# Transformer layer: biased self-attention, masked cross-attention and a four-bit-rounded feed-forward

A Trainium2 kernel in Tile, and a series of changes to it. Each change is traced through the code, then its result is given.

The setup splits each attention weight matrix into a high and a low part through staging tiles that rotate over nine entries, and builds the relative-position bias with eight matmuls against a flip matrix. Ten `Weight` objects then round the feed-forward weights to four-bit values and transpose them, and 32 `Group` objects of two batches each run norms, projections, two attentions and the feed-forward. The steps of these objects are put in one event list, sorted by time, and issued in that order inside `tc.manual_schedule()`. TensorE fills eight one-bank PSUM tags, ScalarE and VectorE evacuate them, GpSimd does part of the elementwise work in SBUF, and head tensors pass through DRAM tiles. The framework derives the semaphores from reads and writes of tiles, and a tile takes a slot of its tag at its first write and gives it back after its last access.

## The inputs

The reference program's inputs, by name, type and shape:

~~~text
x: float32 [64, 128, 256]
ctx_1024: float32 [64, 128, 256]
mask_BxSxS2_ik1: int32 [64, 128, 128]
L0_attn_W_attn: float32 [256, 768]
L0_attn_b_attn: float32 [768]
L0_attn_W_proj: float32 [256, 256]
L0_attn_b_proj: float32 [256]
L0_attn_bias_table: float32 [32, 16]
L0_xattn_Wq: float32 [256, 256]
L0_xattn_Wk: float32 [256, 256]
L0_xattn_Wv: float32 [256, 256]
L0_xattn_Wo: float32 [256, 256]
L0_ffn_w_gate: float32 [704, 256]
L0_ffn_w_up: float32 [704, 256]
L0_ffn_w_down: float32 [256, 704]
~~~

## The kernel

This version passes the check below.

~~~python
import math
from contextlib import ExitStack
import concourse.bass as bass
import concourse.tile as tile
from concourse import mybir
from concourse.masks import make_identity
from concourse._compat import with_exitstack
F32 = mybir.dt.float32
F32R = mybir.dt.float32r
BF16 = mybir.dt.bfloat16
F16 = mybir.dt.float16
I32 = mybir.dt.int32
AF = mybir.ActivationFunctionType
ALU = mybir.AluOpType
AX = mybir.AxisListType
P = 128
NB, T, C = 64, 128, 256
H, DK = 16, 16
NBUCKET = 32
FF = 704
QB = 16
GB = 2
GT = GB * T
NG = NB // GB
HB = 4
NEG = -(2.0**100)
EPS = 1e-5
BELOW_ONE = 1.0 - 2.0**-24
ROUND_C = 1.5 * 2.0**22
EXP_BITS = 0x7F800000
WB = 88
NKD = 6
ET = mybir.EngineType
LIFT = 3.96875
QKI = {"aq": False, "ak": False, "ck": True, "cq": True}
YP = False
MAN = True
REC = None
PERIOD = 1e9
TIMES = None
BANK = {
    "a.tp": "f1", "d.tp": "f1", "f.tp": "f1", "aq": "pm", "ak": "pm", "ck": "pm", "cq": "pm", "av": "pm", "cv": "pm",
    "sa0": "sa0", "sa1": "sa1", "sa2": "sa0", "sa3": "sa1", "sb0": "sb0", "sb1": "sb1", "sb2": "sb0", "sb3": "sb1",
    "y0": "yp", "y1": "yp", "w": "f0", "g": "f0", "u": "f1", "t0": "f0", "t1": "f1", "dn": "f0",
}
BUFS = {
    "hf": 2, "am": 2, "rc": 2, "xn": 1, "st": 1, "lna": 1, "lnd": 1, "lnf": 1, "xT": 2, "xTf": 1, "parts": 2, "rest": 1,
    "dd": 8, "neg": 2, "junk": 2, "two": 2, "twoT": 2, "pr": 2, "ph": 3, "pl": 3, "rden": 2, "y": 2, "yT": 1, "xg": 5,
    "cg": 1, "mg": 1, "nm": 2, "hT": 1, "hE": 1, "ln": 2,
}
BANKSET = ("f0", "f1", "sa0", "sa1", "sb0", "sb1", "yp", "pm")
RDP = "xh"
BANKS = {}
CUR = [None]
NV = 2
NROW = 6 * DK
NST = 4
@with_exitstack
def kernel_body(
    ctx: ExitStack,
    tc: tile.TileContext,
    x, cx, mask, wq1, wk1, wv1, bq1, bk1, bv1, wp1, bp1, table, onehot, flip,
    wq2, wk2, wv2, wo2, w_gate, w_up, w_down, out,
):
    nc = tc.nc
    PSUM = bass.MemoryType.PSUM
    DRAM = bass.MemoryType.DRAM
    const = ctx.enter_context(tc.tile_pool(name="const", bufs=1))
    psum = ctx.enter_context(tc.tile_pool(name="psum", bufs=1, space=PSUM))
    io = ctx.enter_context(tc.tile_pool(name="io", bufs=2))
    act = ctx.enter_context(tc.tile_pool(name="act", bufs=2))
    att = ctx.enter_context(tc.tile_pool(name="att", bufs=2))
    ff = ctx.enter_context(tc.tile_pool(name="ff", bufs=1))
    small = ctx.enter_context(tc.tile_pool(name="small", bufs=4))
    dram = ctx.enter_context(tc.tile_pool(name="dram", bufs=4, space=DRAM))
    def bank(use, name):
        return psum.tile([P, 512], F32, tag=BANKS.get(CUR[0], BANK.get(use, use)), name=name)
    def mm_tile(name):
        return bank("pm", name)
    ident = const.tile([P, P], F32, name="ident")
    make_identity(nc, ident)
    ident_b = const.tile([P, P], BF16, name="ident_b")
    nc.vector.tensor_copy(ident_b, ident)
    ident_r = const.tile([P, P], F32R, name="ident_r")
    nc.vector.tensor_copy(ident_r, ident)
    nident_b = const.tile([P, P], BF16, name="nident_b")
    nc.vector.tensor_scalar(nident_b, ident, -1.0, None, ALU.mult)
    lift = const.tile([P, 1], F32, name="lift")
    nc.vector.memset(lift, LIFT)
    mhalf = const.tile([P, GB], F32, name="mhalf")
    nc.vector.memset(mhalf, -0.5)
    def split(dst_h, dst_l, src):
        nc.scalar.copy(dst_h, src)
        nc.vector.tensor_tensor(dst_l, src, dst_h.bitcast(F32), ALU.subtract)
    stages = [(ff, "hf"), (act, "lnd"), (ff, "xn"), (act, "lnf"), (ff, "st"), (act, "rest"), (ff, "hf"), (att, "pr"), (att, "pr")]
    staged = [0]
    def stage(shape, name):
        pool, tag = stages[staged[0] % len(stages)]
        staged[0] += 1
        return pool.tile(shape, F32, tag=tag, bufs=BUFS[tag], name=name)
    def load_w(src, name, scale=None):
        st = stage([P, 2, C], f"{name}_st")
        nc.sync.dma_start(st, src.rearrange("(c p) n -> p c n", p=P))
        if scale is not None:
            nc.vector.tensor_scalar(st, st, scale, None, ALU.mult)
        w = const.tile([P, 2, 2, C], F32R, name=name)
        split(w[:, 0], w[:, 1], st)
        return w
    def load_rows(pool, src, name, **kw):
        t = pool.tile([P, src.shape[1]], F32, name=name, **kw)
        nc.sync.dma_start(t, src.to_broadcast([P, src.shape[1]]))
        return t
    def load_flat(src, name):
        t = const.tile(list(src.shape), F32, name=name)
        nc.sync.dma_start(t, src)
        return t
    bq1_sb, bk1_sb = load_flat(bq1, "bq1_sb"), load_flat(bk1, "bk1_sb")
    nc.vector.tensor_scalar(bq1_sb, bq1_sb, 1.0 / math.sqrt(DK), None, ALU.mult)
    bias_q = const.tile([P, H, T], BF16, name="bias_q")
    bias_k = const.tile([P, 2, H, T], F32R, name="bias_k")
    wgu = const.tile([P, 2, 2, 2, FF], F32R, name="wgu")
    wd = const.tile([P, 2, NKD, C], F32R, name="wd")
    bvp = const.tile([P, C], F32, name="bvp")
    qst, kst = [], []
    for i in range(NST):
        qst.append(const.tile([P, H, T], BF16, name=f"qst{i}"))
        kst.append(const.tile([P, H, T], BF16, name=f"kst{i}"))
    pick = const.tile([P, 2 * H], BF16, name="pick")
    nc.gpsimd.memset(pick, 0.0)
    nc.vector.tensor_copy(pick[NROW:], ident[NROW:, NROW:])
    for a in range(2):
        sel = pick[NROW:, a * H : (a + 1) * H].unsqueeze(2).to_broadcast([2 * H, H, T])
        if a == 0:
            nc.vector.tensor_copy(kst[0][NROW:], sel)
        else:
            nc.vector.tensor_tensor(kst[0][NROW:], kst[0][NROW:], sel, ALU.add)
    for i in range(1, NST):
        nc.sync.dma_start(kst[i][NROW:], kst[0][NROW:])
    vt = {}
    for kind in "ac":
        vt[kind] = [const.tile([P, GB, H, 3 * DK + 1], BF16, name=f"v_{kind}{i}") for i in range(NV)]
        for t in vt[kind]:
            nc.gpsimd.memset(t[:, :, :, 3 * DK :], 1.0)
    class Fp4:
        def __init__(self, src, rows, n, nm, half=False, exact=False):
            self.src, self.rows, self.n, self.nm, self.exact = src, rows, n, nm, exact
            self.f = 0.5 if half else 1.0
        def blk(self, ap):
            return ap.rearrange("p (b k) -> p b k", k=QB)
        def bcast(self, ap):
            return ap.unsqueeze(2).to_broadcast([self.rows, self.n // QB, QB])
        PARTS = [("am", i) for i in range(4)] + [("xn", 0)] + [("rd", i) for i in range(3)] + [("ml", 0), ("ml", 1)]
        def part(self, n, i):
            nm, nb, rows = self.nm, self.n // QB, self.rows
            if (n, i) == ("am", 0):
                self.am = small.tile([P, FF // QB], F32, tag="am" + nm[0].replace("w", "x"), bufs=BUFS["am"], name=f"am_{nm}")[:rows, :nb]
                nc.vector.tensor_reduce(self.am, self.blk(self.src), AX.X, ALU.max, apply_absolute_value=True)
            elif n == "am":
                if i == 1:
                    nc.vector.tensor_scalar(self.am, self.am, self.f / 6.0, 1e-12, ALU.mult, ALU.max)
                elif i == 2:
                    self.rc = small.tile([P, FF // QB], F32, tag="rc" + nm[0].replace("w", "x"), bufs=BUFS["rc"], name=f"rc_{nm}")[:rows, :nb]
                    nc.vector.reciprocal(self.rc, self.am)
                elif not self.exact:
                    nc.vector.tensor_scalar(self.rc, self.rc, self.f * BELOW_ONE, None, ALU.mult)
            elif n == "xn":
                self.xn = ff.tile([P, FF], F32, tag="xn", bufs=BUFS["xn"], name=f"xn_{nm}")[:rows, : self.n]
                if self.exact:
                    nc.vector.tensor_tensor(self.blk(self.xn), self.blk(self.src), self.bcast(self.rc), ALU.mult)
                    nc.vector.tensor_scalar(self.xn, self.xn, BELOW_ONE, None, ALU.mult)
                    nc.vector.tensor_scalar(self.xn.bitcast(I32), self.xn.bitcast(I32), 1, None, ALU.bitwise_or)
                else:
                    nc.gpsimd.tensor_tensor(self.blk(self.xn), self.blk(self.src), self.bcast(self.rc), ALU.mult)
            elif n == "rd":
                if i == 0:
                    self.st = ff.tile([P, FF], F32, tag="st", bufs=BUFS["st"], name=f"st_{nm}")[:rows, : self.n]
                    nc.vector.tensor_scalar(self.st.bitcast(I32), self.xn.bitcast(I32), EXP_BITS, None, ALU.bitwise_and)
                elif i == 1:
                    nc.vector.tensor_scalar(self.st, self.st, 1.0, ROUND_C, ALU.max, ALU.mult)
                else:
                    (nc.gpsimd if nm[0] in RDP else nc.vector).tensor_tensor(self.xn, self.xn, self.st, ALU.add)
            elif i == 0:
                nc.gpsimd.tensor_tensor(self.xn, self.xn, self.st, ALU.subtract)
            else:
                nc.gpsimd.tensor_tensor(self.blk(self.src), self.blk(self.xn), self.bcast(self.am), ALU.mult)
        def all(self):
            for n, i in self.PARTS:
                self.part(n, i)
    def dense(dst, lhs, rhs, nk=2, first=True, last=True):
        n = 0
        for i in range(nk):
            for a, b in ((0, 0), (0, 1), (1, 0)):
                nc.tensor.matmul(dst, lhs(a, i), rhs(b, i), start=(first and n == 0), stop=(last and n == 3 * nk - 1), skip_group_check=True)
                n += 1
    class Norm:
        def __init__(self, g, kind, ps):
            self.g, self.kind, self.nm, self.ps = g, kind, f"{kind}{g.gi}", ps
        def stats(self):
            src = self.g.xg
            st = small.tile([P, GB, 6], F32, tag="bn", bufs=BUFS["ln"], name=f"bn_{self.nm}")
            self.mv = small.tile([P, GB, 2], F32, tag="mv" + self.kind, bufs=BUFS["ln"], name=f"mv_{self.nm}")
            self.rs = small.tile([P, GB], F32, tag="rs" + self.kind, bufs=BUFS["ln"], name=f"rs_{self.nm}")
            for b in range(GB):
                nc.vector.bn_stats(st[:, b], src[:, b])
            self.st = st
        def moments(self):
            for b in range(GB):
                nc.vector.bn_aggr(self.mv[:, b], self.st[:, b])
        def variance(self):
            nc.vector.tensor_scalar(self.rs, self.mv[:, :, 1], EPS, None, ALU.add)
        def power(self):
            nc.gpsimd.tensor_tensor(self.rs, self.rs, mhalf, ALU.pow)
        def shift(self):
            self.sh = small.tile([P, GB], F32, tag="sh" + self.kind, bufs=BUFS["ln"], name=f"sh_{self.nm}")
            nc.vector.scalar_tensor_tensor(self.sh, self.mv[:, :, 0], -1.0, self.rs, ALU.mult, ALU.mult)
        def scale(self):
            tag = "ln" + self.kind
            self.ln = act.tile([P, GB, C], F32, tag=tag, bufs=BUFS[tag], name=f"ln_{self.nm}")
            for b in range(GB):
                nc.scalar.activation(
                    self.ln[:, b], self.g.xg[:, b], AF.Identity, bias=self.sh[:, b : b + 1], scale=self.rs[:, b : b + 1]
                )
        def turn(self):
            self.tp = bank(self.ps, f"tp_{self.nm}").rearrange("p (c t) -> p c t", c=2)
            for b in range(GB):
                for c in range(2):
                    nc.tensor.transpose(self.tp[:, c, b * T : (b + 1) * T], self.ln[:, b, c * P : (c + 1) * P], ident)
        def high(self):
            tag = "xTf" if self.kind == "f" else "xT"
            self.T = act.tile([P, 2, 2, GT], F32R, tag=tag, bufs=BUFS[tag], name=f"xT_{self.nm}")
            nc.scalar.copy(self.T[:, 0], self.tp)
        def low(self):
            nc.vector.tensor_tensor(self.T[:, 1], self.tp, self.T[:, 0].bitcast(F32), ALU.subtract)
        def steps(self, first="bn ag ep pow sh ln tp hi lo"):
            k = self.kind
            fs = dict(bn=self.stats, ag=self.moments, ep=self.variance, pow=self.power, sh=self.shift, ln=self.scale, tp=self.turn, hi=self.high, lo=self.low)
            return [(f"{k}.{n}", fs[n]) for n in first.split()]
    class Heads:
        def __init__(self, g, kind, srcT, w, bias=None):
            self.g, self.kind, self.nm, self.srcT, self.w, self.bias = g, kind, f"{kind}{g.gi}", srcT, w, bias
            self.order = (2, 1, 0) if kind[1] == "k" else (0, 1, 2)
        def product(self):
            self.pp = bank(self.kind, f"pp_{self.nm}").rearrange("p (b t k) -> p b t k", b=GB, t=2)
            srcT = self.srcT()
            for t in range(2):
                dense(
                    self.pp[:, :, t],
                    lambda a, i: self.w[:, a, i, t * P : (t + 1) * P],
                    lambda a, i: srcT[:, a, i].rearrange("p (b k) -> p b k", b=GB),
                    first=(t == 0),
                    last=not QKI[self.kind],
                )
        def flat(self, i):
            return self.parts[:, :, self.order[i]].rearrange("p b t k -> p b (t k)")
        def part(self, i):
            if i == 0:
                self.parts = act.tile([P, GB, 3, 2, T], BF16, tag="parts", bufs=BUFS["parts"], name=f"parts_{self.nm}")
            if self.bias is None:
                nc.scalar.copy(self.flat(i), self.pp.rearrange("p b t k -> p b (t k)"))
            else:
                for t in range(2):
                    nc.scalar.activation(
                        self.parts[:, :, self.order[i], t], self.pp[:, :, t], AF.Identity, bias=self.bias[:, t : t + 1]
                    )
        def take(self, i):
            nc.tensor.matmul(
                self.pp.rearrange("p b t k -> p b (t k)"), nident_b, self.flat(i),
                start=False, stop=(i == 1), skip_group_check=True,
            )
        def rest(self):
            self.r = act.tile([P, GB, 2, T], F32, tag="rest", bufs=BUFS["rest"], name=f"rest_{self.nm}")
            if self.bias is None:
                nc.vector.tensor_tensor(
                    self.r.rearrange("p b t k -> p b (t k)"), self.pp.rearrange("p b t k -> p b (t k)"), self.flat(0), ALU.subtract
                )
            else:
                for t in range(2):
                    nc.vector.scalar_tensor_tensor(
                        self.r[:, :, t], self.pp[:, :, t], self.bias[:, t : t + 1],
                        self.parts[:, :, self.order[0], t], ALU.add, ALU.subtract,
                    )
        def mid(self):
            nc.scalar.copy(self.flat(1), self.r.rearrange("p b t k -> p b (t k)"))
        def low(self):
            nc.gpsimd.tensor_tensor(self.flat(2), self.r.rearrange("p b t k -> p b (t k)"), self.flat(1), ALU.subtract)
        def store(self, b):
            if b == 0:
                self.dd = dram.tile([GB, 3, C, T], BF16, tag="dd", bufs=BUFS["dd"], name=f"dd_{self.nm}")
            nc.sync.dma_start(
                self.dd[b].rearrange("a (t p) k -> p (a t) k", p=P), self.parts[:, b].rearrange("p a t k -> p (a t) k")
            )
        def steps(self):
            if QKI[self.kind]:
                fs = [("mm", self.product), ("p0", lambda: self.part(0)), ("n1", lambda: self.take(0)),
                      ("p1", lambda: self.part(1)), ("n2", lambda: self.take(1)), ("p2", lambda: self.part(2))]
            else:
                fs = [("mm", self.product), ("p0", lambda: self.part(0)), ("r", self.rest), ("p1", self.mid), ("p2", self.low)]
            fs += [("st0", lambda: self.store(0)), ("st1", lambda: self.store(1))]
            return [(f"{self.kind}.{n}", f) for n, f in fs]
    class Values:
        def __init__(self, g, kind, srcT, w):
            self.g, self.kind, self.nm, self.srcT, self.w = g, kind, f"{kind}{g.gi}", srcT, w
            self.v = vt[kind[0]][g.gi % NV]
        def product(self):
            self.vp = bank(self.kind, f"vp_{self.nm}").rearrange("p (b n) -> p b n", b=GB)
            srcT = self.srcT()
            for b in range(GB):
                dense(
                    self.vp[:, b], lambda a, i: srcT[:, a, i, b * T : (b + 1) * T], lambda a, i: self.w[:, a, i],
                    first=(b == 0), last=False,
                )
        def part(self, i):
            nc.scalar.copy(self.v[:, :, :, i * DK : (i + 1) * DK], self.vp.rearrange("p b (h d) -> p b h d", d=DK))
        def take(self, i):
            for b in range(GB):
                nc.tensor.matmul(
                    self.vp[:, b], nident_b, self.v[:, b, :, i * DK : (i + 1) * DK],
                    start=False, stop=(i == 1 and b == GB - 1), skip_group_check=True,
                )
        def steps(self):
            fs = [("mm", self.product), ("p0", lambda: self.part(0)), ("n1", lambda: self.take(0)),
                  ("p1", lambda: self.part(1)), ("n2", lambda: self.take(1)), ("p2", lambda: self.part(2))]
            return [(f"{self.kind}.{n}", f) for n, f in fs]
    class Attention:
        def __init__(self, g, kind, b):
            self.g, self.kind, self.b, self.nm = g, kind, b, f"{kind}{g.gi}_{b}"
            self.pr, self.ph, self.pl, self.yb, self.y, self.yo, self.rden = {}, {}, {}, {}, {}, {}, {}
        def load(self, which):
            slot = count[which] % NST
            count[which] += 1
            src = self.g.heads[self.kind + which].dd[self.b].rearrange("a (d h) k -> (a d) (h k)", h=H)
            if which == "q":
                st = self.q = qst[slot]
            else:
                st = self.k = kst[slot]
            row = 0
            for n in (3, 2, 1):
                dst = st[row : row + n * DK].rearrange("r h k -> r (h k)")
                nc.sync.dma_start(dst, src[: n * DK] if which == "q" else src[(3 - n) * DK :])
                row += n * DK
        def scores(self, g):
            self.sa = bank(f"sa{g}", f"sa_{self.nm}_{g}").rearrange("p (r k) -> p r k", r=HB)
            for r in range(HB):
                h = g * HB + r
                nc.tensor.matmul(
                    self.sa[:, r], self.q[:NROW, h], self.k[:NROW, h], start=(r == 0),
                    stop=(r == HB - 1), skip_group_check=True,
                )
            self.sas = getattr(self, "sas", {})
            self.sas[g] = self.sa
        def maxima(self, g):
            if g == 0:
                self.neg = small.tile([P, H], F32, tag="neg", bufs=BUFS["neg"], name=f"neg_{self.nm}")
            sa = self.sas[g]
            for r in range(HB):
                h = g * HB + r
                junk = att.tile([P, T], BF16, tag="junk", bufs=BUFS["junk"], name=f"junk_{self.nm}_{h}")
                nc.vector.tensor_tensor_reduce(
                    junk, sa[:, r], bias_q[:, h] if self.kind == "a" else self.g.mask[:, self.b], op0=ALU.add, op1=ALU.max,
                    scale=1.0, scalar=NEG, accum_out=self.neg[:, h : h + 1],
                )
        def two_parts(self):
            self.two = small.tile([P, 2, H], BF16, tag="two", bufs=BUFS["two"], name=f"two_{self.nm}")
            nc.vector.tensor_scalar(self.two[:, 0], self.neg, -1.0, None, ALU.mult)
        def two_low(self):
            nc.vector.scalar_tensor_tensor(self.two[:, 1], self.neg, -1.0, self.two[:, 0], ALU.mult, ALU.subtract)
        def turn_max(self):
            self.tm = self.sas[H // HB - 1].rearrange("p r k -> p (r k)").bitcast(BF16)[: 2 * H, :P]
            nc.tensor.transpose(self.tm, self.two.rearrange("p a h -> p (a h)"), ident_b)
        def copy_max(self):
            self.twoT = small.tile([2 * H, P], BF16, tag="twoT", bufs=BUFS["twoT"], name=f"twoT_{self.nm}")
            nc.scalar.copy(self.twoT, self.tm)
        def spread_max(self):
            nc.sync.dma_start(self.q[NROW:], self.twoT.unsqueeze(1).to_broadcast([2 * H, H, T]))
        def scores_t(self, g):
            self.sb = getattr(self, "sb", {})
            sb = self.sb[g] = bank(f"sb{g}", f"sb_{self.nm}_{g}").rearrange("p (r k) -> p r k", r=HB)
            hs = slice(g * HB, (g + 1) * HB)
            for r in range(HB):
                h = g * HB + r
                nc.tensor.matmul(sb[:, r], self.k[:, h], self.q[:, h], start=(r == 0), stop=False, skip_group_check=True)
            if self.kind == "a":
                for a in range(2):
                    nc.tensor.matmul(sb, ident_r, bias_k[:, a, hs], start=False, stop=(a == 1), skip_group_check=True)
            else:
                nc.tensor.matmul(
                    sb, self.g.mask[:, self.b], ident_b.unsqueeze(1).to_broadcast([P, HB, T]),
                    start=False, stop=True, skip_group_check=True,
                )
        def exponent(self, g):
            self.pr[g] = att.tile([P, HB, T], F32, tag="pr", bufs=BUFS["pr"], name=f"pr_{self.nm}_{g}")
            nc.scalar.activation(self.pr[g], self.sb[g], AF.Exp, bias=lift)
        def high(self, g):
            self.ph[g] = att.tile([P, HB, T], F16, tag="ph", bufs=BUFS["ph"], name=f"ph_{self.nm}_{g}")
            nc.scalar.copy(self.ph[g], self.pr[g])
        def low(self, g):
            self.pl[g] = att.tile([P, HB, T], F16, tag="pl", bufs=BUFS["pl"], name=f"pl_{self.nm}_{g}")
            nc.gpsimd.tensor_tensor(self.pl[g], self.pr[g], self.ph[g], ALU.subtract)
        def sums(self, o):
            HH = H // 2
            self.yb[o] = bank(f"y{o}", f"yp_{self.nm}_{o}")
            y = self.y[o] = self.yb[o][:, : HH * (3 * DK + 1)].rearrange("p (h n) -> p h n", h=HH)
            n = 0
            for g in (2 * o, 2 * o + 1):
                for r in range(HB):
                    h = g * HB + r
                    for p in (self.ph[g], self.pl[g]):
                        nc.tensor.matmul(
                            y[:, h - o * HH], p[:, r], self.g.vals[self.kind].v[:, self.b, h],
                            start=(n == 0), stop=(n == 2 * HH - 1), skip_group_check=True,
                        )
                        n += 1
        def weigh(self, o):
            HH = H // 2
            rden = small.tile([P, HH], F32, tag="rden", bufs=BUFS["rden"], name=f"rden_{self.nm}_{o}")
            nc.vector.reciprocal(rden, self.y[o][:, :, 3 * DK])
            self.yo[o] = att.tile([P, HH, DK], F32, tag="y", bufs=BUFS["y"], name=f"y_{self.nm}_{o}")
            nc.vector.tensor_reduce(
                self.yo[o], self.y[o][:, :, : 3 * DK].rearrange("p h (c d) -> p h d c", c=3), AX.X, ALU.add
            )
            self.rden[o] = rden
        def over_sum(self, o):
            rden = self.rden[o]
            HH = H // 2
            (nc.gpsimd if YP else nc.vector).tensor_tensor(self.yo[o], self.yo[o], rden.unsqueeze(2).to_broadcast([P, HH, DK]), ALU.mult)
        def turn(self, o):
            nc.tensor.transpose(self.yb[o][:, :P], self.yo[o].rearrange("p h d -> p (h d)"), ident)
        def turn_high(self, o):
            if o == 0:
                self.yT = att.tile([P, 2, 2, T], F32R, tag="yT", bufs=BUFS["yT"], name=f"yT_{self.nm}")
            nc.scalar.copy(self.yT[:, 0, o], self.yb[o][:, :P])
        def turn_low(self, o):
            nc.vector.tensor_tensor(self.yT[:, 1, o], self.yb[o][:, :P], self.yT[:, 0, o].bitcast(F32), ALU.subtract)
        def project(self):
            w = wp1_sb if self.kind == "a" else wo2_sb
            self.po = self.yb[1][:, C : 2 * C]
            dense(self.po, lambda a, i: self.yT[:, a, i], lambda a, i: w[:, a, i])
        def add(self):
            x = self.g.xg[:, self.b]
            nc.vector.tensor_tensor(x, self.po, x, ALU.add)
        def steps(self):
            fs = [("lq", lambda: self.load("q")), ("lk", lambda: self.load("k"))]
            for g in range(H // HB):
                fs += [(f"sa{g}", lambda g=g: self.scores(g)), (f"mx{g}", lambda g=g: self.maxima(g))]
            fs += [("tw0", self.two_parts), ("tw1", self.two_low), ("tm", self.turn_max), ("tw", self.copy_max), ("bc", self.spread_max)]
            for g in range(H // HB):
                fs += [(f"sb{g}", lambda g=g: self.scores_t(g)), (f"ex{g}", lambda g=g: self.exponent(g)),
                       (f"ph{g}", lambda g=g: self.high(g)), (f"pl{g}", lambda g=g: self.low(g))]
            for o in range(2):
                fs += [(f"av{o}", lambda o=o: self.sums(o)), (f"cb{o}", lambda o=o: self.weigh(o)), (f"cm{o}", lambda o=o: self.over_sum(o)),
                       (f"yt{o}", lambda o=o: self.turn(o)), (f"yh{o}", lambda o=o: self.turn_high(o)),
                       (f"yl{o}", lambda o=o: self.turn_low(o))]
            fs += [("po", self.project), ("ad", self.add)]
            return [(f"{self.kind}{self.b}.{n}", f) for n, f in fs]
    class Feed:
        def __init__(self, g, b):
            self.g, self.b, self.nm = g, b, f"{g.gi}_{b}"
            self.gp, self.up = {}, {}
        def mat(self, half, m):
            bk = bank("gu"[m], f"{'gu'[m]}p{self.nm}_{half}")[:, : FF // 2]
            (self.gp, self.up)[m][half] = bk
            nn = slice(half * (FF // 2), (half + 1) * (FF // 2))
            xT = self.g.norms["f"].T
            dense(bk, lambda a, i: xT[:, a, i, self.b * T : (self.b + 1) * T], lambda a, i: wgu[:, a, i, m, nn])
        def gate(self, half):
            if half == 0:
                self.hf = ff.tile([P, FF], F32, tag="hf", bufs=BUFS["hf"], name=f"hf{self.nm}")
                self.q = Fp4(self.hf, P, FF, f"h{self.nm}", half=True)
            nn = slice(half * (FF // 2), (half + 1) * (FF // 2))
            nc.scalar.activation(self.hf[:, nn], self.gp[half], AF.Tanh, scale=0.5)
        def gated(self, half):
            nn = slice(half * (FF // 2), (half + 1) * (FF // 2))
            nc.vector.scalar_tensor_tensor(self.hf[:, nn], self.hf[:, nn], 1.0, self.gp[half], ALU.add, ALU.mult)
        def both(self, half):
            nn = slice(half * (FF // 2), (half + 1) * (FF // 2))
            nc.vector.tensor_tensor(self.hf[:, nn], self.up[half], self.hf[:, nn], ALU.mult)
        def turn(self, part):
            k0, k1 = ((0, 4), (4, NKD))[part]
            self.tp = getattr(self, "tp", {})
            tp = self.tp[part] = bank(f"t{part}", f"ht{self.nm}_{part}")
            for kt in range(k0, k1):
                kn = min(P, FF - kt * P)
                nc.tensor.transpose(tp[:kn, (kt - k0) * T : (kt - k0 + 1) * T], self.hf[:, kt * P : kt * P + kn], ident)
        def turn_high(self, part):
            tp = self.tp[part]
            if part == 0:
                self.hT = ff.tile([P, 2, NKD - 1, T], F32R, tag="hT", bufs=BUFS["hT"], name=f"hT{self.nm}")
                nc.scalar.copy(self.hT[:, 0, :4], tp.rearrange("p (k t) -> p k t", t=T))
            else:
                self.hE = ff.tile([P, T], F32R, tag="hE", bufs=BUFS["hE"], name=f"hE{self.nm}")
                nc.scalar.copy(self.hT[:, 0, 4], tp[:, :T])
                nc.scalar.copy(self.hE[:64], tp[:64, T : 2 * T])
        def turn_low(self, part):
            tp = self.tp[part]
            if part == 0:
                nc.vector.tensor_tensor(
                    self.hT[:, 1, :4], tp.rearrange("p (k t) -> p k t", t=T), self.hT[:, 0, :4].bitcast(F32), ALU.subtract
                )
            else:
                nc.vector.tensor_tensor(self.hT[:, 1, 4], tp[:, :T], self.hT[:, 0, 4].bitcast(F32), ALU.subtract)
                nc.vector.tensor_tensor(self.hE[64:], tp[:64, T : 2 * T], self.hE[:64].bitcast(F32), ALU.subtract)
        def down(self):
            self.po = bank("dn", f"dp{self.nm}")[:, :C]
            terms = [(self.hT[:, a, i], wd[:, w, i]) for i in range(NKD - 1) for a, w in ((0, 0), (0, 1), (1, 0))]
            terms += [(self.hE, wd[:, 0, NKD - 1]), (self.hE, wd[:, 1, NKD - 1])]
            for n, (l, r) in enumerate(terms):
                nc.tensor.matmul(self.po, l, r, start=(n == 0), stop=(n == len(terms) - 1))
        def add(self):
            x = self.g.xg[:, self.b]
            nc.vector.tensor_tensor(x, self.po, x, ALU.add)
        def q_steps(self):
            return [(f"{n}{i}", lambda n=n, i=i: self.q.part(n, i)) for n, i in Fp4.PARTS]
        def steps(self):
            fs = []
            for h in range(2):
                fs += [(f"g{h}", lambda h=h: self.mat(h, 0)), (f"th{h}", lambda h=h: self.gate(h)),
                       (f"gt{h}", lambda h=h: self.gated(h)), (f"u{h}", lambda h=h: self.mat(h, 1)),
                       (f"bo{h}", lambda h=h: self.both(h))]
            fs += self.q_steps()
            for p in range(2):
                fs += [(f"t{p}", lambda p=p: self.turn(p)), (f"hi{p}", lambda p=p: self.turn_high(p)),
                       (f"lo{p}", lambda p=p: self.turn_low(p))]
            fs += [("dn", self.down), ("ad", self.add)]
            return [(f"f{self.b}.{n}", f) for n, f in fs]
    class Group:
        def __init__(self, gi):
            self.gi, self.bs = gi, slice(gi * GB, (gi + 1) * GB)
            self.norms = {"a": Norm(self, "a", "a.tp"), "d": Norm(self, "d", "d.tp"), "f": Norm(self, "f", "f.tp")}
            na, nd = self.norms["a"], self.norms["d"]
            self.heads = {
                "aq": Heads(self, "aq", lambda: na.T, wq1_sb, bq1_sb), "ak": Heads(self, "ak", lambda: na.T, wk1_sb, bk1_sb),
                "ck": Heads(self, "ck", lambda: self.cT, wk2_sb), "cq": Heads(self, "cq", lambda: nd.T, wq2_sb),
            }
            self.vals = {"a": Values(self, "av", lambda: na.T, wv1_sb), "c": Values(self, "cv", lambda: self.cT, wv2_sb)}
            self.att = [Attention(self, k, b) for k in "ac" for b in range(GB)]
            self.feed = [Feed(self, b) for b in range(GB)]
        def load(self):
            self.xg = io.tile([P, GB, C], F32, tag="xg", bufs=BUFS["xg"], name=f"xg{self.gi}")
            nc.sync.dma_start(self.xg, x[self.bs].rearrange("b t d -> t b d"))
        def bias(self):
            nc.gpsimd.tensor_tensor(self.xg, self.xg, bvp.unsqueeze(1).to_broadcast([P, GB, C]), ALU.add)
        def load_ctx(self):
            self.cg = io.tile([P, 2, GT], F32, tag="cg", bufs=BUFS["cg"], name=f"cg{self.gi}")
            nc.sync.dma_start(self.cg, cx[self.gi].rearrange("c p t -> p c t"))
        def ctx_high(self):
            self.cT = act.tile([P, 2, 2, GT], F32R, tag="xT", bufs=BUFS["xT"], name=f"xT_c{self.gi}")
            nc.scalar.copy(self.cT[:, 0], self.cg)
        def ctx_low(self):
            nc.gpsimd.tensor_tensor(self.cT[:, 1], self.cg, self.cT[:, 0].bitcast(F32), ALU.subtract)
        def load_mask(self):
            self.mg = io.tile([P, GB, T], I32, tag="mg", bufs=BUFS["mg"], name=f"mg{self.gi}")
            nc.sync.dma_start(self.mg, mask[self.bs].rearrange("b t s -> t b s"))
        def mask_out(self):
            self.mask = act.tile([P, GB, T], BF16, tag="nm", bufs=BUFS["nm"], name=f"nm{self.gi}")
            nc.vector.tensor_scalar(self.mask, self.mg, 0.0, NEG, ALU.is_equal, ALU.mult)
        def quant(self):
            ln = self.norms["f"].ln
            self.q = Fp4(ln.rearrange("p b d -> p (b d)"), P, GB * C, f"x{self.gi}")
            self.q.part("am", 0)
        def store(self):
            nc.sync.dma_start(out[self.bs].rearrange("b t d -> t b d"), self.xg)
        def steps(self):
            fs = [("xg", self.load)] + self.norms["a"].steps() + self.heads["aq"].steps() + self.heads["ak"].steps()
            fs += self.vals["a"].steps() + [("a.bv", self.bias)]
            fs += [("cg", self.load_ctx), ("c.hi", self.ctx_high), ("c.lo", self.ctx_low), ("mg", self.load_mask), ("nm", self.mask_out)]
            fs += self.heads["ck"].steps() + self.vals["c"].steps()
            fs += self.att[0].steps() + self.att[1].steps() + self.norms["d"].steps() + self.heads["cq"].steps()
            fs += self.att[2].steps() + self.att[3].steps()
            fs += self.norms["f"].steps("bn ag ep pow sh ln")
            fs += [("x.am0", self.quant)] + [(f"x.{n}{i}", lambda n=n, i=i: self.q.part(n, i)) for n, i in Fp4.PARTS[1:]]
            fs += self.norms["f"].steps("tp hi lo") + self.feed[0].steps() + self.feed[1].steps() + [("out", self.store)]
            return fs
    class Weight:
        def __init__(self, m, i):
            self.m, self.i, self.nm, self.tps = m, i, f"w{m}{i}", {}
        def load(self):
            wn = ff.tile([P, FF], F32, tag="hf", bufs=BUFS["hf"], name=f"wn{self.nm}")
            if self.m < 2:
                self.wn = wn[:WB, : 2 * C]
                self.w3 = self.wn.rearrange("p (a k) -> p a k", a=2)
                src = (w_gate, w_up)[self.m]
                nc.sync.dma_start(
                    self.w3, src[2 * self.i * WB : 2 * (self.i + 1) * WB].rearrange("(a p) k -> p a k", p=WB)
                )
                self.q = Fp4(self.wn, WB, 2 * C, self.nm, exact=True)
            else:
                self.wn = wn
                nc.sync.dma_start(wn, w_down[self.i * P : (self.i + 1) * P])
                self.q = Fp4(wn, P, FF, self.nm, exact=True)
        def kts(self, part):
            return range(4) if part == 0 else range(4, NKD)
        def turn(self, part):
            if self.m < 2:
                tp = self.tps[part] = bank("w", f"wt{self.nm}").rearrange("p (k a n) -> p k a n", k=2, a=2)
                for a in range(2):
                    for k in range(2):
                        nc.tensor.transpose(tp[:, k, a, :WB], self.w3[:, a, k * P : (k + 1) * P], ident[:WB, :WB])
                return
            tp = self.tps[part] = bank("w", f"wt{self.nm}_{part}")
            for kt in self.kts(part):
                kn = min(P, FF - kt * P)
                nc.tensor.transpose(tp[:kn, (kt % 4) * P : (kt % 4 + 1) * P], self.wn[:, kt * P : kt * P + kn], ident)
        def rooms(self, part):
            if self.m < 2:
                for a in range(2):
                    nn = slice((2 * self.i + a) * WB, (2 * self.i + a + 1) * WB)
                    yield wgu[:, 0, :, self.m, nn], wgu[:, 1, :, self.m, nn], self.tps[part][:, :, a, :WB]
            else:
                nn = slice(self.i * P, (self.i + 1) * P)
                for kt in self.kts(part):
                    kn = min(P, FF - kt * P)
                    yield wd[:kn, 0, kt, nn], wd[:kn, 1, kt, nn], self.tps[part][:kn, (kt % 4) * P : (kt % 4 + 1) * P]
        def high(self, part):
            for h, l, src in self.rooms(part):
                nc.scalar.copy(h, src)
            if self.m == 2 and part == 1:
                nc.scalar.copy(wd[64:, 0, NKD - 1, self.i * P : (self.i + 1) * P], self.tps[part][:64, P : 2 * P])
        def low(self, part):
            for h, l, src in self.rooms(part):
                nc.vector.tensor_tensor(l, src, h.bitcast(F32), ALU.subtract)
        def steps(self):
            fs = [("ld", self.load)] + [(f"{n}{i}", lambda n=n, i=i: self.q.part(n, i)) for n, i in Fp4.PARTS if (n, i) != ("am", 3)]
            for p in range(1 if self.m < 2 else 2):
                fs += [(f"t{p}", lambda p=p: self.turn(p)), (f"hi{p}", lambda p=p: self.high(p)), (f"lo{p}", lambda p=p: self.low(p))]
            return [(f"{self.nm}.{n}", f) for n, f in fs]
    tab_sb = small.tile([NBUCKET + 1, H], F32, name="tab_sb", bufs=1)
    nc.scalar.dma_start(tab_sb, table)
    oh_sb = stage([NBUCKET + 1, 2, 256], "oh_sb")
    nc.scalar.dma_start(oh_sb, onehot)
    flip_sb = att.tile([P, P], F32, tag="y", bufs=BUFS["y"], name="flip_sb")
    nc.scalar.dma_start(flip_sb, flip)
    line = mm_tile("line")
    nc.tensor.matmul(line[:H, :], tab_sb, oh_sb.rearrange("b o j -> b (o j)"), start=True, stop=True)
    line_sb = stage([H, 2, 256], "line_sb")
    nc.vector.tensor_copy(line_sb.rearrange("h o j -> h (o j)"), line[:H, :])
    line_d = dram.tile([H, 2, 256], F32, name="line_d", bufs=1)
    nc.scalar.dma_start(line_d, line_sb)
    wq1_sb = load_w(wq1, "wq1_sb", 1.0 / math.sqrt(DK))
    wk1_sb, wv1_sb = load_w(wk1, "wk1_sb"), load_w(wv1, "wv1_sb")
    for o in range(2):
        for g in range(H // HB):
            rev = stage([P, HB, T], f"rev{o}{g}")
            src = bass.AP(
                tensor=line_d.tensor,
                offset=line_d.offset + g * HB * 512 + o * 256,
                ap=[[1, P], [512, HB], [1, T]],
            )
            nc.scalar.dma_start(rev, src)
            fp = psum.tile([P, 512], F32, tag=BANKSET[o * (H // HB) + g], name=f"fl{o}{g}")
            nc.tensor.matmul(fp, flip_sb, rev.rearrange("p g t -> p (g t)"), start=True, stop=True)
            fp = fp.rearrange("p (g t) -> p g t", g=HB)
            hs = slice(g * HB, (g + 1) * HB)
            if o == 0:
                nc.scalar.copy(bias_q[:, hs], fp)
            else:
                split(bias_k[:, 0, hs], bias_k[:, 1, hs], fp)
    def bias_out():
        bv = small.tile([P, 2], F32, bufs=1, name="bv_sb")
        nc.scalar.dma_start(bv, bv1)
        wf = stage([P, 2, C], "wp_f")
        nc.sync.dma_start(wf, wp1.rearrange("(c p) n -> p c n", p=P))
        bp = load_rows(att, bp1, "bp_sb", tag="y", bufs=BUFS["y"])
        tp = mm_tile("bvp_ps")[:, :C]
        for c in range(2):
            nc.tensor.matmul(
                tp, bv[:, c : c + 1].to_broadcast([P, P]), wf[:, c], start=(c == 0), stop=(c == 1)
            )
        nc.vector.tensor_tensor(bvp, tp, bp, ALU.add)
    bias_out()
    wp1_sb = load_w(wp1, "wp1_sb")
    wk2_sb, wv2_sb = load_w(wk2, "wk2_sb"), load_w(wv2, "wv2_sb")
    wq2_sb, wo2_sb = load_w(wq2, "wq2_sb", 1.0 / math.sqrt(DK)), load_w(wo2, "wo2_sb")
    nc.vector.memset(wd[64:, 1, NKD - 1].bitcast(F32), 0.0)
    count = {"q": 0, "k": 0}
    events = []
    for gi in range(NG):
        for n, (key, f) in enumerate(Group(gi).steps()):
            events.append(((TIMES[key] if TIMES else n) + gi * PERIOD, gi, n, key, f))
    for wi, w in enumerate([Weight(m, i) for i in range(4) for m in (0, 1)] + [Weight(2, i) for i in range(2)]):
        for n, (key, f) in enumerate(w.steps()):
            events.append((TIMES[key] if TIMES else -1e9 + 100 * wi + n, -1, n, key, f))
    events.sort(key=lambda e: e[:3])
    with tc.manual_schedule() if MAN else ExitStack():
        for t, gi, n, key, f in events:
            if REC is not None:
                REC(gi, key, nc)
            CUR[0] = key
            f()
    if REC is not None:
        REC(-1, None, nc)
def _buckets():
    import numpy as np
    max_exact = NBUCKET // 2
    hot = np.zeros((NBUCKET + 1, 255), np.float32)
    for j in range(255):
        d = j - 127
        if d < 0:
            hot[NBUCKET, j] = 1.0
            continue
        b = d
        if d >= max_exact:
            b = max_exact + int(math.log(d / max_exact) / math.log(128 / max_exact) * (NBUCKET - max_exact))
        hot[min(b, NBUCKET - 1), j] = 1.0
    both = np.zeros((NBUCKET + 1, 2, 256), np.float32)
    both[:, 0, :255] = hot[:, ::-1]
    both[:, 1, :255] = hot
    return both
def _by_dim(w):
    return w.reshape(w.shape[:-1] + (H, DK)).swapaxes(-1, -2).reshape(w.shape)
def _layout(i):
    import numpy as np
    wa, ba = i["L0_attn_W_attn"], i["L0_attn_b_attn"]
    table = np.full((NBUCKET + 1, H), NEG, np.float32)
    table[:NBUCKET] = i["L0_attn_bias_table"]
    return {
        "x": i["x"],
        "cx": i["ctx_1024"].reshape(-1, GB, T, 2, P).transpose(0, 3, 4, 1, 2).reshape(-1, 2, P, GT),
        "mask": i["mask_BxSxS2_ik1"],
        "wq1": _by_dim(wa[:, :C]),
        "wk1": _by_dim(wa[:, C : 2 * C]),
        "wv1": wa[:, 2 * C :],
        "bq1": _by_dim(ba[:C]).reshape(2, P).T,
        "bk1": _by_dim(ba[C : 2 * C]).reshape(2, P).T,
        "bv1": ba[2 * C :].reshape(2, P).T,
        "wp1": i["L0_attn_W_proj"],
        "bp1": i["L0_attn_b_proj"].reshape(1, C),
        "table": table,
        "onehot": _buckets(),
        "flip": np.eye(P, dtype=np.float32)[::-1],
        "wq2": _by_dim(i["L0_xattn_Wq"].T),
        "wk2": _by_dim(i["L0_xattn_Wk"].T),
        "wv2": i["L0_xattn_Wv"].T,
        "wo2": i["L0_xattn_Wo"].T,
        "w_gate": i["L0_ffn_w_gate"],
        "w_up": i["L0_ffn_w_up"],
        "w_down": i["L0_ffn_w_down"],
    }
def kernel(**inputs):
    import numpy as _np
    import concourse.bacc as _bacc
    from concourse.bass_utils import run_bass_kernel_spmd as _run
    nc = _bacc.Bacc("TRN2", target_bir_lowering=False, num_devices=1)
    arrays, args = {}, []
    for name, a in _layout({k: _np.asarray(v) for k, v in inputs.items()}).items():
        a = _np.ascontiguousarray(a)
        arrays[f"in_{name}_dram"] = a
        args.append(nc.dram_tensor(f"in_{name}_dram", a.shape, mybir.dt.from_np(a.dtype), kind="ExternalInput").ap())
    args.append(nc.dram_tensor("out_0_dram", (NB, T, C), F32, kind="ExternalOutput").ap())
    with tile.TileContext(nc, schedule_with_timeline_sim=True) as tc:
        kernel_body(tc, *args)
    r = _run(nc, [arrays], core_ids=[0])
    return r.results[0]["out_0_dram"]
~~~

## The check

Each version is built for the chip and then run in the instruction-level simulator with its race detector on. The run must end, and the outputs must be finite and agree with the reference within bounds. A version can fail by a data race (a PSUM bank conflict among them), a semaphore race, a deadlock, NaN or inf, wrong values, a read of memory that it has not written, or a refusal by the build. The simulator fills memory that was never written with NaN and refuses most reads of bytes that still belong to an earlier tile. Tile gives a tile its slot at its first write; tiles of one tag take their slots in the order in which the code first writes them, while other ready work may be reordered; a deadlock over slots is found when the kernel is built.

## Change 1, to the kernel above

~~~diff
--- before.py
+++ after.py
@@ -627,7 +627,7 @@
     nc.scalar.dma_start(tab_sb, table)
     oh_sb = stage([NBUCKET + 1, 2, 256], "oh_sb")
     nc.scalar.dma_start(oh_sb, onehot)
-    flip_sb = att.tile([P, P], F32, tag="y", bufs=BUFS["y"], name="flip_sb")
+    flip_sb = stage([P, P], "flip_sb")
     nc.scalar.dma_start(flip_sb, flip)
     line = mm_tile("line")
     nc.tensor.matmul(line[:H, :], tab_sb, oh_sb.rearrange("b o j -> b (o j)"), start=True, stop=True)
~~~

The tile `flip_sb` is taken from the rotation in `stage` instead of the tag `y`, and every later `stage` call moves on by one entry. Two things are to be checked: whether no later `stage` tile needs the slot of `flip_sb` before the last matmul that reads `flip_sb`, and whether the tags now given to `line_sb` and the `load_w` tiles come free in time.

`stages` has nine entries and each `stage` call moves on by one. `oh_sb` takes entry 0 and `flip_sb` entry 1, tag `lnd`, with `"lnd": 1`. `line_sb` and three `load_w` tiles take entries 2 to 5, `rev00` to `rev02` entries 6 to 8, `rev03` entry 0, and `rev10` entry 1 again.

All eight matmuls `nc.tensor.matmul(fp, flip_sb, rev.rearrange("p g t -> p (g t)"), start=True, stop=True)` read `flip_sb`, and only four of them come before `rev10`. The DMA that first writes `rev10` waits for the single `lnd` slot. The slot waits for the remaining four readers of `flip_sb`. The first of these, the fifth matmul, also reads `rev10` and so waits for that DMA. One slot, one holder, and the circle is closed.

At the second place `line_sb` is the first tile of `xn`, and the staging tiles of `wq1`, `wk1` and `wv1` are the first of `lnf`, `st` and `rest`, so each finds its slot empty. The setup stops at the load of `rev10`.

Verdict: it deadlocks.

Result: the version deadlocked.

~~~text
DeadlockException: Deadlock detected!
Tile rev10_175 (needed by I-176, InstDMACopy from kernel.py::648) is waiting for a slot of tag 'lnd' of pool 'act' (bufs=1); all of that tag's slots are held by flip_sb_131.
If the tiles on a line above must be live at the same time, raise bufs= for their tag or give some of them another tag.
  line 749, in kernel: with tile.TileContext(nc, schedule_with_timeline_sim=True) as tc:
~~~

## Change 2, to the kernel above

~~~diff
--- before.py
+++ after.py
@@ -49,7 +49,6 @@
     "cg": 1, "mg": 1, "nm": 2, "hT": 1, "hE": 1, "ln": 2,
 }
 BANKSET = ("f0", "f1", "sa0", "sa1", "sb0", "sb1", "yp", "pm")
-RDP = "xh"
 BANKS = {}
 CUR = [None]
 NV = 2
@@ -178,7 +177,7 @@
                 elif i == 1:
                     nc.vector.tensor_scalar(self.st, self.st, 1.0, ROUND_C, ALU.max, ALU.mult)
                 else:
-                    (nc.gpsimd if nm[0] in RDP else nc.vector).tensor_tensor(self.xn, self.xn, self.st, ALU.add)
+                    nc.vector.tensor_tensor(self.xn, self.xn, self.st, ALU.add)
             elif i == 0:
                 nc.gpsimd.tensor_tensor(self.xn, self.xn, self.st, ALU.subtract)
             else:
@@ -344,7 +343,12 @@
                 h = g * HB + r
                 nc.tensor.matmul(
                     self.sa[:, r], self.q[:NROW, h], self.k[:NROW, h], start=(r == 0),
-                    stop=(r == HB - 1), skip_group_check=True,
+                    stop=(self.kind == "a" and r == HB - 1), skip_group_check=True,
+                )
+            if self.kind == "c":
+                nc.tensor.matmul(
+                    self.sa, ident_b, self.g.mask[:, self.b].unsqueeze(1).to_broadcast([P, HB, T]),
+                    start=False, stop=True, skip_group_check=True,
                 )
             self.sas = getattr(self, "sas", {})
             self.sas[g] = self.sa
@@ -352,11 +356,14 @@
             if g == 0:
                 self.neg = small.tile([P, H], F32, tag="neg", bufs=BUFS["neg"], name=f"neg_{self.nm}")
             sa = self.sas[g]
+            if self.kind == "c":
+                nc.vector.tensor_reduce(self.neg[:, g * HB : (g + 1) * HB], sa, AX.X, ALU.max)
+                return
             for r in range(HB):
                 h = g * HB + r
                 junk = att.tile([P, T], BF16, tag="junk", bufs=BUFS["junk"], name=f"junk_{self.nm}_{h}")
                 nc.vector.tensor_tensor_reduce(
-                    junk, sa[:, r], bias_q[:, h] if self.kind == "a" else self.g.mask[:, self.b], op0=ALU.add, op1=ALU.max,
+                    junk, sa[:, r], bias_q[:, h], op0=ALU.add, op1=ALU.max,
                     scale=1.0, scalar=NEG, accum_out=self.neg[:, h : h + 1],
                 )
         def two_parts(self):
~~~

For kind "c", `scores` adds the mask with a matmul and `maxima` becomes one `tensor_reduce`, while the rounding add in `Fp4.part` always runs on VectorE. Two things are to be checked: whether the matmul of `ident_b` and `self.g.mask` adds each mask entry to its own query and key in all heads of `self.sa`, and whether `tensor_reduce` puts each head's maximum in its column of `self.neg`.

In `scores`, `self.q[:NROW, h]` is the stationary operand, so `self.sa[:, r]` has queries on partitions and keys on columns. `load_mask` arranges `"b t s -> t b s"`, which gives `self.g.mask[:, self.b]` the same axes. With `ident_b` stationary, mask row t lands on partition t, and the broadcast repeats its 128 keys for four heads: 512 columns, one bank. By the Trainium skill, page "PSUM — Partial Sum Buffer", the matmul with `start` at r = 0 clears the bank's written bits; heads 1 to 3 then overwrite their own columns and set the bits. The mask matmul has `start=False`, finds all 512 columns set, and adds. Zero and -2**100 are exact in bf16.

`self.sa` is viewed as `p r k`, and `AX.X` reduces the innermost k, leaving four values in the order of r. They fill columns `g * HB : (g + 1) * HB`, so g from 0 to 3 covers all 16 columns before `two_parts`. A row without an open key gives -2**100, the floor that `scalar=NEG` gave before. The add in `Fp4.part` keeps its operands, so the tracked reads still place it after the writes of `self.xn` and `self.st` and before the subtract.

Verdict: it passes the check.

Result: the version passed the check.

## Change 3, on top of change 2

~~~diff
--- before.py
+++ after.py
@@ -579,7 +579,7 @@
             return fs
     class Weight:
         def __init__(self, m, i):
-            self.m, self.i, self.nm, self.tps = m, i, f"w{m}{i}", {}
+            self.m, self.i, self.nm = m, i, f"w{m}{i}"
         def load(self):
             wn = ff.tile([P, FF], F32, tag="hf", bufs=BUFS["hf"], name=f"wn{self.nm}")
             if self.m < 2:
@@ -598,35 +598,35 @@
             return range(4) if part == 0 else range(4, NKD)
         def turn(self, part):
             if self.m < 2:
-                tp = self.tps[part] = bank("w", f"wt{self.nm}").rearrange("p (k a n) -> p k a n", k=2, a=2)
+                self.tp = bank("w", f"wt{self.nm}").rearrange("p (k a n) -> p k a n", k=2, a=2)
                 for a in range(2):
                     for k in range(2):
-                        nc.tensor.transpose(tp[:, k, a, :WB], self.w3[:, a, k * P : (k + 1) * P], ident[:WB, :WB])
+                        nc.tensor.transpose(self.tp[:, k, a, :WB], self.w3[:, a, k * P : (k + 1) * P], ident[:WB, :WB])
                 return
-            tp = self.tps[part] = bank("w", f"wt{self.nm}_{part}")
+            self.tp = bank("w", f"wt{self.nm}_{part}")
             for kt in self.kts(part):
                 kn = min(P, FF - kt * P)
-                nc.tensor.transpose(tp[:kn, (kt % 4) * P : (kt % 4 + 1) * P], self.wn[:, kt * P : kt * P + kn], ident)
+                nc.tensor.transpose(self.tp[:kn, (kt % 4) * P : (kt % 4 + 1) * P], self.wn[:, kt * P : kt * P + kn], ident)
         def rooms(self, part):
             if self.m < 2:
                 for a in range(2):
                     nn = slice((2 * self.i + a) * WB, (2 * self.i + a + 1) * WB)
-                    yield wgu[:, 0, :, self.m, nn], wgu[:, 1, :, self.m, nn], self.tps[part][:, :, a, :WB]
+                    yield wgu[:, 0, :, self.m, nn], wgu[:, 1, :, self.m, nn], self.tp[:, :, a, :WB]
             else:
                 nn = slice(self.i * P, (self.i + 1) * P)
                 for kt in self.kts(part):
                     kn = min(P, FF - kt * P)
-                    yield wd[:kn, 0, kt, nn], wd[:kn, 1, kt, nn], self.tps[part][:kn, (kt % 4) * P : (kt % 4 + 1) * P]
+                    yield wd[:kn, 0, kt, nn], wd[:kn, 1, kt, nn], self.tp[:kn, (kt % 4) * P : (kt % 4 + 1) * P]
         def high(self, part):
             for h, l, src in self.rooms(part):
                 nc.scalar.copy(h, src)
             if self.m == 2 and part == 1:
-                nc.scalar.copy(wd[64:, 0, NKD - 1, self.i * P : (self.i + 1) * P], self.tps[part][:64, P : 2 * P])
+                nc.scalar.copy(wd[64:, 0, NKD - 1, self.i * P : (self.i + 1) * P], self.tp[:64, P : 2 * P])
         def low(self, part):
             for h, l, src in self.rooms(part):
                 nc.vector.tensor_tensor(l, src, h.bitcast(F32), ALU.subtract)
         def steps(self):
-            fs = [("ld", self.load)] + [(f"{n}{i}", lambda n=n, i=i: self.q.part(n, i)) for n, i in Fp4.PARTS if (n, i) != ("am", 3)]
+            fs = [("ld", self.load)] + [(f"{n}{i}", lambda n=n, i=i: self.q.part(n, i)) for n, i in Fp4.PARTS]
             for p in range(1 if self.m < 2 else 2):
                 fs += [(f"t{p}", lambda p=p: self.turn(p)), (f"hi{p}", lambda p=p: self.high(p)), (f"lo{p}", lambda p=p: self.low(p))]
             return [(f"{self.nm}.{n}", f) for n, f in fs]
~~~

`Weight` keeps its transposed bank in a single attribute `self.tp` instead of the dictionary `self.tps`, and its steps now include `("am", 3)`. Two things are to be checked: whether `high` and `low` of one part are issued before `turn` of the next part rebinds `self.tp`, and whether the step `("am", 3)` leaves `self.rc` unchanged when `exact` is true.

A weight's steps are `ld`, ten `Fp4` parts, then `t0`, `hi0`, `lo0`, and for `m` equal to 2 also `t1`, `hi1`, `lo1`: 14 or 17 steps. The event time is `-1e9 + 100 * wi + n`, and 17 is below 100, so one weight's steps all precede the next weight's. `rooms` is a generator that looks up `self.tp` while `high` or `low` walks it, and both walk it to the end inside their own step. `lo0` has n = 13 and `t1` n = 14, so every use of part 0 is issued before the name is rebound. The bank `f0` has one slot, and the first transpose of part 1 waits until the reads of `hi0` and `lo0` are done.

For `("am", 3)`, `part` enters the branch `elif n == "am":`, where i is neither 1 nor 2, and reaches `elif not self.exact:`. `Weight.load` builds every `Fp4` with `exact=True`, so the condition is false and no instruction is emitted. `self.rc` keeps the plain reciprocal.

Verdict: it passes the check.

Result: the version passed the check.

## Change 4, on top of change 3

~~~diff
--- before.py
+++ after.py
@@ -683,9 +683,9 @@
     for gi in range(NG):
         for n, (key, f) in enumerate(Group(gi).steps()):
             events.append(((TIMES[key] if TIMES else n) + gi * PERIOD, gi, n, key, f))
-    for wi, w in enumerate([Weight(m, i) for i in range(4) for m in (0, 1)] + [Weight(2, i) for i in range(2)]):
+    for w in [Weight(m, i) for i in range(4) for m in (0, 1)] + [Weight(2, i) for i in range(2)]:
         for n, (key, f) in enumerate(w.steps()):
-            events.append((TIMES[key] if TIMES else -1e9 + 100 * wi + n, -1, n, key, f))
+            events.append((TIMES[key] if TIMES else -1e9 + n, -1, n, key, f))
     events.sort(key=lambda e: e[:3])
     with tc.manual_schedule() if MAN else ExitStack():
         for t, gi, n, key, f in events:
~~~

The offset `100 * wi` is dropped from the event times, so the ten `Weight` objects are sorted by step number rather than one after another. Two things are to be checked: whether the slots of `hf`, `am`, `rc`, `xn` and `st` can serve the weights in the new order, and whether each `self.tp` is read by `high` and `low` before its bank or name is reused.

Within each weight `ld` has n = 0, `am0` n = 1, `am1` n = 2 and `t0` n = 11. With equal offsets the sort puts ten `ld` first and ten `am0` after them, and the loop issues them so inside `tc.manual_schedule()`. Tag `hf` has two slots. The loads of `w00` and `w10` take both; the load of `w01` waits until `w00` has made its last access, the transposes of `t0`.

`t0` of `w00` needs its `am1` on VectorE. That is queued behind `am0` of `w01`, which reads the tile still to be loaded. The Trainium skill, page "PSUM — Partial Sum Buffer", states that VectorE's queue is strict FIFO. So load waits for slot, slot for `t0`, `t0` for `am1`, `am1` behind `am0` of `w01`, and that for the load. `amx` with two slots and `xn` and `st` with one fall short too, but at later steps than `ld`.

Each object owns its `self.tp` and keeps `t0`, `hi0`, `lo0` in order; no transpose is reached.

Verdict: it deadlocks.

Result: the version deadlocked.

~~~text
DeadlockException: Deadlock detected!
Tile wnw01_242 (needed by I-243, InstDMACopy from kernel.py::589) is waiting for a slot of tag 'hf' of pool 'ff' (bufs=2); all of that tag's slots are held by wnw00_238, wnw10_240.
If the tiles on a line above must be live at the same time, raise bufs= for their tag or give some of them another tag.
  line 756, in kernel: with tile.TileContext(nc, schedule_with_timeline_sim=True) as tc:
~~~

## Change 5, on top of change 3

~~~diff
--- before.py
+++ after.py
@@ -48,7 +48,6 @@
     "dd": 8, "neg": 2, "junk": 2, "two": 2, "twoT": 2, "pr": 2, "ph": 3, "pl": 3, "rden": 2, "y": 2, "yT": 1, "xg": 5,
     "cg": 1, "mg": 1, "nm": 2, "hT": 1, "hE": 1, "ln": 2,
 }
-BANKSET = ("f0", "f1", "sa0", "sa1", "sb0", "sb1", "yp", "pm")
 BANKS = {}
 CUR = [None]
 NV = 2
@@ -127,14 +126,13 @@
     pick = const.tile([P, 2 * H], BF16, name="pick")
     nc.gpsimd.memset(pick, 0.0)
     nc.vector.tensor_copy(pick[NROW:], ident[NROW:, NROW:])
-    for a in range(2):
-        sel = pick[NROW:, a * H : (a + 1) * H].unsqueeze(2).to_broadcast([2 * H, H, T])
-        if a == 0:
-            nc.vector.tensor_copy(kst[0][NROW:], sel)
-        else:
-            nc.vector.tensor_tensor(kst[0][NROW:], kst[0][NROW:], sel, ALU.add)
-    for i in range(1, NST):
-        nc.sync.dma_start(kst[i][NROW:], kst[0][NROW:])
+    for i in range(NST):
+        for a in range(2):
+            sel = pick[NROW:, a * H : (a + 1) * H].unsqueeze(2).to_broadcast([2 * H, H, T])
+            if a == 0:
+                nc.gpsimd.tensor_copy(kst[i][NROW:], sel)
+            else:
+                nc.gpsimd.tensor_tensor(kst[i][NROW:], kst[i][NROW:], sel, ALU.add)
     vt = {}
     for kind in "ac":
         vt[kind] = [const.tile([P, GB, H, 3 * DK + 1], BF16, name=f"v_{kind}{i}") for i in range(NV)]
@@ -653,7 +651,7 @@
                 ap=[[1, P], [512, HB], [1, T]],
             )
             nc.scalar.dma_start(rev, src)
-            fp = psum.tile([P, 512], F32, tag=BANKSET[o * (H // HB) + g], name=f"fl{o}{g}")
+            fp = mm_tile(f"fl{o}{g}")
             nc.tensor.matmul(fp, flip_sb, rev.rearrange("p g t -> p (g t)"), start=True, stop=True)
             fp = fp.rearrange("p (g t) -> p g t", g=HB)
             hs = slice(g * HB, (g + 1) * HB)
~~~

The rows `kst[i][NROW:]` are built on GpSimd for every `i`, and the `fl` tiles of the bias setup all use `mm_tile` instead of the tags in `BANKSET`. Two things are to be checked: whether each `fl` tile in bank `pm` is fully read before the next is written, and whether every `kst[i][NROW:]` holds both halves of `pick` before `scores_t` reads it.

During setup `CUR[0]` is `None`, so `mm_tile` resolves to tag `pm`, one bank with one slot, and `[P, 512]` F32 fills it exactly. Eight `fl` tiles pass through it. Each is written by one matmul, then read by one ScalarE copy for o = 0, or by the ScalarE copy and VectorE subtract of `split` for o = 1. The next `fl` matmul takes the slot after those reads, and the reads wait for their own matmul, the subtract also for the copy, and for nothing of a later `fl` tile. `line` before them is read by the copy into `line_sb`, so the chain runs forward. `BANKSET` had this one use.

For each `kst[i]`, `nc.gpsimd.tensor_copy(kst[i][NROW:], sel)` writes rows 96 to 127 from columns 0 to 15 of `pick`, and the add brings in columns 16 to 31. `pick` has its memset and its identity block before, and the tracked reads order copy, add and the matmul of `scores_t`. `load` writes only 48 + 32 + 16 = 96 rows, so the 32 selector rows stay intact in all four tiles.

Verdict: it passes the check.

Result: the version passed the check.

## Change 6, to the kernel above

~~~diff
--- before.py
+++ after.py
@@ -646,7 +646,7 @@
                 ap=[[1, P], [512, HB], [1, T]],
             )
             nc.scalar.dma_start(rev, src)
-            fp = psum.tile([P, 512], F32, tag=BANKSET[o * (H // HB) + g], name=f"fl{o}{g}")
+            fp = mm_tile(f"fl{o}{g}")
             nc.tensor.matmul(fp, flip_sb, rev.rearrange("p g t -> p (g t)"), start=True, stop=True)
             fp = fp.rearrange("p (g t) -> p g t", g=HB)
             hs = slice(g * HB, (g + 1) * HB)
@@ -676,9 +676,9 @@
     for gi in range(NG):
         for n, (key, f) in enumerate(Group(gi).steps()):
             events.append(((TIMES[key] if TIMES else n) + gi * PERIOD, gi, n, key, f))
-    for wi, w in enumerate([Weight(m, i) for i in range(4) for m in (0, 1)] + [Weight(2, i) for i in range(2)]):
+    for w in [Weight(m, i) for i in range(4) for m in (0, 1)] + [Weight(2, i) for i in range(2)]:
         for n, (key, f) in enumerate(w.steps()):
-            events.append((TIMES[key] if TIMES else -1e9 + 100 * wi + n, -1, n, key, f))
+            events.append((TIMES[key] if TIMES else -1e9 + n, -1, n, key, f))
     events.sort(key=lambda e: e[:3])
     with tc.manual_schedule() if MAN else ExitStack():
         for t, gi, n, key, f in events:
~~~

The `fl` tiles of the bias setup move to `mm_tile`, and the events of the `Weight` objects lose the offset `100 * wi`. Two things are to be checked: whether the single bank `pm` can pass from each `fl` tile to the next, and whether the slots of `hf`, `am`, `rc`, `xn` and `st` can serve ten weights whose steps are sorted by step number.

`mm_tile` resolves to tag `pm`, one slot, because `CUR[0]` is still `None` in the setup. Each of the eight `fl` tiles is written by one matmul and read by a ScalarE copy, or by the two operations of `split`. Those reads need that matmul, and the subtract also the copy, but nothing of a later `fl` tile; after them the slot goes to the next `fl` tile. Each of the eight tiles gets the bank in turn.

The ten weights now share times: `ld` sorts at -1e9, `am0` at -1e9 + 1, `am1` at -1e9 + 2, `t0` at -1e9 + 10. Ten loads are therefore issued first, into tag `hf` with two slots. `w00` and `w10` hold both until their transposes in `t0`. The load of `w01` waits for one of them. Both `t0` depend on an `am1`, and VectorE, an in-order queue, has `am0` of `w01` ahead of every `am1`. That `am0` reads the tile of `w01` and waits for its load, so no slot is ever freed. `amx` (two slots), `xn` and `st` (one each) would jam likewise, but their claims begin after the loads.

Verdict: it deadlocks.

Result: the version deadlocked.

~~~text
DeadlockException: Deadlock detected!
Tile wnw01_242 (needed by I-243, InstDMACopy from kernel.py::582) is waiting for a slot of tag 'hf' of pool 'ff' (bufs=2); all of that tag's slots are held by wnw00_238, wnw10_240.
If the tiles on a line above must be live at the same time, raise bufs= for their tag or give some of them another tag.
  line 749, in kernel: with tile.TileContext(nc, schedule_with_timeline_sim=True) as tc:
~~~

## Change 7, to the kernel above

~~~diff
--- before.py
+++ after.py
@@ -659,7 +659,8 @@
         nc.scalar.dma_start(bv, bv1)
         wf = stage([P, 2, C], "wp_f")
         nc.sync.dma_start(wf, wp1.rearrange("(c p) n -> p c n", p=P))
-        bp = load_rows(att, bp1, "bp_sb", tag="y", bufs=BUFS["y"])
+        bp = stage([P, C], "bp_sb")
+        nc.sync.dma_start(bp, bp1.to_broadcast([P, C]))
         tp = mm_tile("bvp_ps")[:, :C]
         for c in range(2):
             nc.tensor.matmul(
~~~

In `bias_out`, the tile `bp` comes from the rotation in `stage` and is loaded by its own DMA, so later `stage` calls move on by one entry. Two things are to be checked: whether `wf` and `bp` hold separate slots until `bvp` is written, and whether the tags now given to the later `load_w` tiles come free without waiting on work that needs those tiles.

Thirteen `stage` calls come before `wp_f`, so `wf` takes entry 4, tag `st` of pool `ff`, and `bp` takes entry 5, tag `rest` of pool `act`. These are different slots. `st` was last held by the staging tile of `wv1`, read by its `split`, and `rest` by `rev00`, read by the first flip matmul; both are earlier work. `wf` stays until the two matmuls into `tp`, `bp` until `nc.vector.tensor_tensor(bvp, tp, bp, ALU.add)`. The new DMA reads `bp1.to_broadcast([P, C])`, the same view that `load_rows` builds, since `bp1` has C columns.

The later tiles follow on. `wp1` takes `hf`, where `rev01` ends at its matmul. `wk2` and `wv2` take the two `pr` slots, left by `rev02` and `rev03`. `wq2` takes the other `hf` slot, left by `rev10`, and `wo2` takes `lnd`, left by `rev11`. Each earlier holder is last read by a flip matmul that needs no later staging tile, so each slot comes free and no wait turns back.

Verdict: it passes the check.

Result: the version passed the check.

## Change 8, on top of change 7

~~~diff
--- before.py
+++ after.py
@@ -45,7 +45,7 @@
 }
 BUFS = {
     "hf": 2, "am": 2, "rc": 2, "xn": 1, "st": 1, "lna": 1, "lnd": 1, "lnf": 1, "xT": 2, "xTf": 1, "parts": 2, "rest": 1,
-    "dd": 8, "neg": 2, "junk": 2, "two": 2, "twoT": 2, "pr": 2, "ph": 3, "pl": 3, "rden": 2, "y": 2, "yT": 1, "xg": 5,
+    "dd": 8, "neg": 2, "junk": 1, "two": 2, "twoT": 2, "pr": 2, "ph": 3, "pl": 3, "rden": 2, "y": 2, "yT": 1, "xg": 6,
     "cg": 1, "mg": 1, "nm": 2, "hT": 1, "hE": 1, "ln": 2,
 }
 BANKSET = ("f0", "f1", "sa0", "sa1", "sb0", "sb1", "yp", "pm")
@@ -627,7 +627,7 @@
     nc.scalar.dma_start(tab_sb, table)
     oh_sb = stage([NBUCKET + 1, 2, 256], "oh_sb")
     nc.scalar.dma_start(oh_sb, onehot)
-    flip_sb = att.tile([P, P], F32, tag="y", bufs=BUFS["y"], name="flip_sb")
+    flip_sb = stage([P, P], "flip_sb")
     nc.scalar.dma_start(flip_sb, flip)
     line = mm_tile("line")
     nc.tensor.matmul(line[:H, :], tab_sb, oh_sb.rearrange("b o j -> b (o j)"), start=True, stop=True)
~~~

The tag `junk` gets one buffer and `xg` six, and `flip_sb` is taken from the rotation in `stage` instead of the tag `y`. Two things are to be checked: whether one `junk` slot and six `xg` slots suit the issue order and the SBUF space, and whether no later `stage` tile needs the slot of `flip_sb` before the last matmul that reads it.

`junk` is written by VectorE and never read, so with one slot each write simply follows the last. `PERIOD` puts one group's steps before the next group's in the issue order, and five `xg` slots already served it, so six do too. An `xg` slot adds 2 × 256 × 4 = 2,048 bytes per partition and `junk` returns 256. Both tags are first written in the event loop, after the setup, and do not enter its order.

In the setup `oh_sb` takes entry 0 of the nine `stages` and `flip_sb` entry 1, tag `lnd`, one slot. `line_sb` and three `load_w` tiles take 2 to 5, `rev00` to `rev02` take 6 to 8, `rev03` wraps to 0, and `rev10` comes to entry 1.

`flip_sb` has eight reading matmuls, of which four precede `rev10`. The DMA into `rev10` waits for the `lnd` slot, the slot waits for the fifth to eighth matmul, and the fifth has `rev10` as its moving operand and waits for that DMA. With one slot the circle closes and the setup cannot go on.

Verdict: it deadlocks.

Result: the version deadlocked.

~~~text
DeadlockException: Deadlock detected!
Tile rev10_175 (needed by I-176, InstDMACopy from kernel.py::648) is waiting for a slot of tag 'lnd' of pool 'act' (bufs=1); all of that tag's slots are held by flip_sb_131.
If the tiles on a line above must be live at the same time, raise bufs= for their tag or give some of them another tag.
  line 750, in kernel: with tile.TileContext(nc, schedule_with_timeline_sim=True) as tc:
~~~
